# A change to a kernel

A Trainium2 kernel in Tile for eight cores. Each change is traced through the code before it is run; then its result is given, and at the end why.

## The inputs

From the reference program:

~~~python
kernel_name = 'mk_xattn_ffn_d1_seqx_r4_bb728b'
~~~

The reference program's inputs, by name, type and shape, before any split over the cores:

~~~text
x: bfloat16 [8, 512, 256]
ctx_1024: bfloat16 [8, 64, 256]
L0_xattn_w1: bfloat16 [256, 1024]
L0_xattn_b1: bfloat16 [1024]
L0_xattn_w2: bfloat16 [1024, 256]
L0_xattn_b2: bfloat16 [256]
L0_xattn_g1: bfloat16 [256]
L0_xattn_beta1: bfloat16 [256]
L0_xattn_g2: bfloat16 [256]
L0_xattn_beta2: bfloat16 [256]
L0_xattn_g3: bfloat16 [256]
L0_xattn_beta3: bfloat16 [256]
L0_ffn_w_gate: bfloat16 [704, 256]
L0_ffn_w_up: bfloat16 [704, 256]
L0_ffn_w_down: bfloat16 [256, 704]
~~~

## The kernel

This version passes the check below.

~~~python
import concourse.bass as bass
import concourse.tile as tile
from concourse import mybir
from concourse.masks import make_identity
from contextlib import nullcontext
dt = mybir.dt
F32, BF, FH, I32, I16 = dt.float32, dt.bfloat16, dt.float16, dt.int32, dt.int16
A = mybir.AluOpType
AF = mybir.ActivationFunctionType
AX = mybir.AxisListType
EPS = 1e-5
ALL = [list(range(8))]
def input_shard_spec():
    ax = ("core_a", "core_b", "hbm")
    return {
        "x": (ax, None, None),
        "ctx_1024": (ax, None, None),
        "L0_ffn_w_gate": (ax, None),
        "L0_ffn_w_up": (ax, None),
        "L0_ffn_w_down": ("core_a", ("core_b", "hbm")),
    }
def kernel(tc, ins, outs):
    nc = tc.nc
    out = outs[0]
    V, S, P, T = nc.vector, nc.scalar, nc.gpsimd, nc.tensor
    p_ = lambda n: "L0_xattn_" + n
    NT = 4
    GR = [(0, 1), (2, 3)]
    with (
        tc.tile_pool(name="sb", bufs=1) as sb,
        tc.tile_pool(name="wk", bufs=3) as wk,
        tc.tile_pool(name="psS", bufs=3, space=bass.MemoryType.PSUM) as psS,
        tc.tile_pool(name="psT", bufs=1, space=bass.MemoryType.PSUM) as psT,
        tc.tile_pool(name="psH", bufs=1, space=bass.MemoryType.PSUM) as psH,
        tc.tile_pool(name="psZ", bufs=2, space=bass.MemoryType.PSUM) as psZ,
        tc.tile_pool(name="psW", bufs=1, space=bass.MemoryType.PSUM) as psW,
    ):
        def st(shape, d, name):
            return sb.tile(shape, d, name=name)
        def wt(shape, d, tag):
            return wk.tile(shape, d, name=tag, tag=tag)
        x01 = [st([128, 256], BF, f"x{t}") for t in range(2)]
        x23 = st([128, 2, 256], BF, "x23")
        nc.sync.dma_start(out=x01[0][:], in_=ins["x"][0, 0:128, :])
        nc.scalar.dma_start(out=x01[1][:], in_=ins["x"][0, 128:256, :])
        S.preload_act_table_set("natural_log_exp_and_others")
        nc.sync.dma_start(out=x23[:], in_=ins["x"][0, 256:512, :].rearrange("(t p) d -> p t d", p=128))
        xt = [x01[0][:], x01[1][:], x23[:, 0, :], x23[:, 1, :]]
        z = st([65, 256], BF, "z")
        nc.sync.dma_start(out=z[0:64, :], in_=ins["ctx_1024"][0, :, :])
        vecs = st([16, 128], BF, "vecs")
        for i, n in enumerate(("beta1", "g1", "beta2", "g2")):
            nc.sync.dma_start(out=vecs[2 * i:2 * i + 2, :], in_=ins[p_(n)][:].rearrange("(c p) -> c p", p=128))
        nc.sync.dma_start(out=vecs[8:16, :], in_=ins[p_("b1")][:].rearrange("(c p) -> c p", p=128))
        gb = {}
        for n in ("g1", "g2", "beta2", "b2", "g3", "beta3"):
            gb[n] = st([128, 256], BF, "bc_" + n)
            if n == "g2":
                wgu = st([88, 2, 256], BF, "wgu")
                nc.sync.dma_start(out=wgu[:, 0, :], in_=ins["L0_ffn_w_gate"][:, :])
                nc.sync.dma_start(out=wgu[:, 1, :], in_=ins["L0_ffn_w_up"][:, :])
                wdn = st([128, 176], BF, "wdn")
                nc.sync.dma_start(out=wdn[:], in_=ins["L0_ffn_w_down"][:, :])
            nc.sync.dma_start(out=gb[n][:], in_=ins[p_(n)][:].partition_broadcast(128))
        nc.sync.dma_start(out=z[64:65, :], in_=ins[p_("beta1")][:].unsqueeze(0))
        w1 = st([128, 2, 1024], BF, "w1")
        nc.sync.dma_start(out=w1[:], in_=ins[p_("w1")][:, :].rearrange("(c p) f -> p c f", p=128))
        w2 = st([128, 8, 256], BF, "w2")
        nc.sync.dma_start(out=w2[:], in_=ins[p_("w2")][:, :].rearrange("(c p) f -> p c f", p=128))
        idf = st([128, 128], F32, "idf")
        make_identity(nc, idf[:])
        idh = st([128, 128], FH, "idh")
        P.tensor_copy(idh[:], idf[:])
        idb = st([128, 128], BF, "idb")
        P.tensor_copy(idb[:], idf[:])
        warm = st([128, 256], FH, "warm")
        P.memset(warm[:], 0.0)
        mask = st([128, 128], FH, "mask")
        P.memset(mask[:], 0.0)
        P.affine_select(out=mask[:], in_=mask[:], compare_op=A.is_ge, fill=-30000.0, base=0,
                        pattern=[[-1, 128]], channel_multiplier=1)
        onesh = st([1, 128], FH, "onesh")
        P.memset(onesh[:], 1.0)
        mhalf = st([128, 1], F32, "mhalf")
        P.memset(mhalf[:], -0.5)
        import math
        lneps = st([128, 1], F32, "lneps")
        V.memset(lneps[:], math.log(1e-12))
        epsc = st([128, 1], F32, "epsc")
        V.memset(epsc[:], EPS)
        dsend = st([128, 2, 128], BF, "dsend")
        P.memset(dsend[:], 0.0)
        def stats(src, nm):
            b6 = st([128, 6], F32, f"b6_{nm}")
            V.bn_stats(out=b6[:], in_=src)
            mv = st([128, 2], F32, f"mv_{nm}")
            V.bn_aggr(out=mv[:], in_=b6[:])
            return mv
        last_act, last_sq, last_vrelu = [None], [None], [None]
        def ln_act(src, nm, eps):
            mv = stats(src, nm)
            lv = st([128, 1], F32, f"lv_{nm}")
            S.activation(out=lv[:], in_=mv[:, 1:2], func=AF.Ln, bias=eps, scale=1.0)
            r = st([128, 1], F32, f"r_{nm}")
            last_act[0] = S.activation(out=r[:], in_=lv[:], func=AF.Exp, scale=-0.5)
            return mv, lv, r
        def neg_mean_r(mv, r, nm):
            nmr = st([128, 1], F32, f"nmr_{nm}")
            P.tensor_scalar(out=nmr[:], in0=mv[:, 0:1], scalar1=r[:], scalar2=-1.0, op0=A.mult, op1=A.mult)
            return nmr
        last_pow, last_exp, last_relu = [None], [None], [None]
        def rstd_pow(var, scale, nm, eng=None):
            ve = st([128, 1], F32, f"ve_{nm}")
            (eng or V).tensor_scalar(out=ve[:], in0=var, scalar1=scale, scalar2=EPS, op0=A.mult, op1=A.add)
            r = st([128, 1], F32, f"r_{nm}")
            last_pow[0] = P.tensor_tensor(out=r[:], in0=ve[:], in1=mhalf[:], op=A.pow)
            return ve, r
        q_add, marks = {}, {}
        def quant_tail(v, nm, np_, shape, sc_view, o_view, fp32, halves=False, after=None):
            e = wt([np_] + shape, F32 if fp32 else FH, f"e_{nm[0]}")
            if fp32:
                V.tensor_scalar(out=e[:].bitcast(I32), in0=v[:].bitcast(I32), scalar1=0x7F800000, scalar2=None, op0=A.bitwise_and)
            cuts = [slice(0, 8), slice(8, 16)] if halves else [slice(0, shape[0])]
            if not fp32:
                for c in cuts:
                    with tc.issue_after(after.ins) if after else nullcontext():
                        V.tensor_scalar(out=e[:, c].bitcast(I16), in0=v[:, c].bitcast(I16), scalar1=0x7C00, scalar2=None, op0=A.bitwise_and)
            m = wt([np_] + shape, FH, f"m_{nm[0]}")
            q = wt([np_] + shape, FH, f"q_{nm[0]}")
            for c in cuts:
                V.tensor_scalar(out=m[:, c], in0=e[:, c], scalar1=1.0, scalar2=768.0, op0=A.max, op1=A.mult)
            for c in cuts:
                q_add[nm] = V.tensor_tensor(out=q[:, c], in0=v[:, c], in1=m[:, c], op=A.add)
            for c in cuts:
                V.tensor_tensor(out=q[:, c], in0=q[:, c], in1=m[:, c], op=A.subtract)
                marks["q", nm] = V.tensor_tensor(out=o_view[:, c], in0=q[:, c], in1=sc_view[:, c], op=A.mult)
        def wquant(w3, nm, np_, nb, o_view):
            am = st([np_, nb], F32, f"am_{nm}")
            V.tensor_reduce(out=am[:], in_=w3, op=A.max, axis=AX.X, apply_absolute_value=True)
            sc = st([np_, nb], F32, f"sc_{nm}")
            V.tensor_scalar(out=sc[:], in0=am[:], scalar1=1.0 / 6.0, scalar2=1e-12, op0=A.mult, op1=A.max)
            iv = st([np_, nb], F32, f"iv_{nm}")
            V.reciprocal(out=iv[:], in_=sc[:])
            V.tensor_scalar(out=iv[:], in0=iv[:], scalar1=1.0 - 2.0 ** -12, scalar2=None, op0=A.mult)
            v = st([np_, nb, 16], F32, f"v_{nm}")
            V.tensor_tensor(out=v[:], in0=w3, in1=iv[:].unsqueeze(2).to_broadcast([np_, nb, 16]), op=A.mult)
            quant_tail(v, nm, np_, [nb, 16], sc[:].unsqueeze(2).to_broadcast([np_, nb, 16]), o_view, True)
        gall = st([128, 8, 2, 2, 88], FH, "gall")
        dall = st([128, 8, 2, 128], BF, "dall")
        def gate_up_weights():
            wq = st([88, 2, 16, 16], FH, "wq")
            for g in range(2):
                wquant(wgu[:, g, :].rearrange("p (b j) -> p b j", j=16), f"gu{g}", 88, 16,
                       wq[:, g].rearrange("p j b -> p b j"))
            gsend = st([128, 2, 2, 88], FH, "gsend")
            tp = psT.tile([128, 2, 2, 88], FH, name="T", tag="T")
            for c in range(2):
                for g in range(2):
                    T.transpose(tp[:, c, g, :], wq[:, g, 8 * c:8 * c + 8, :].rearrange("p j b -> p (j b)"), idh[0:88, 0:88])
            S.copy(out=gsend[:], in_=tp[:])
            with tc.collective(replica_groups=ALL, shared_outs=[gall[:]], sems=1) as cc:
                cc.remote_dma_broadcast_einops(gall[:].rearrange("p r c g f -> p r (c g f)"), gsend[:].rearrange("p c g f -> p (c g f)"),
                                               remote_sem=cc.sems[0], repeat="R p f -> S p R f")
                cc.wait_inc(cc.sems[0], 16, acquire=[gall[:]])
        def down_weights():
            wdq = st([128, 16, 11], BF, "wdq")
            wquant(wdn[:].rearrange("p (b j) -> p b j", j=16), "dn", 128, 11, wdq[:].rearrange("p j b -> p b j"))
            tp = psT.tile([88, 2, 128], BF, name="T", tag="T")
            for s in range(2):
                T.transpose(tp[:, s, :], wdq[:, 8 * s:8 * s + 8, :].rearrange("p j b -> p (j b)"), idb[:])
            S.copy(out=dsend[0:88], in_=tp[:])
            with tc.collective(replica_groups=ALL, shared_outs=[dall[:]], sems=1) as cc:
                cc.remote_dma_broadcast_einops(dall[:].rearrange("p r s f -> p r (s f)"), dsend[:].rearrange("p s f -> p (s f)"),
                                               remote_sem=cc.sems[0], repeat="R p f -> S p R f")
                cc.wait_inc(cc.sems[0], 16, acquire=[dall[:]])
        y0h, xb = [None] * NT, [None] * NT
        sd0, ev0 = [None] * NT, [None] * NT
        yT = st([128, 2, 512], FH, "yT")
        for t in range(NT):
            mv, lv, r = ln_act(xt[t], f"a{t}", epsc[:])
            y0h[t] = st([128, 256], FH, f"y0h{t}")
            V.tensor_scalar(out=y0h[t][:], in0=xt[t], scalar1=mv[:, 0:1], scalar2=r[:], op0=A.subtract, op1=A.mult)
            pool_, tag_ = ((psT, "T"), (psH, "H"))[t % 2]
            tp = pool_.tile([128, 2, 128], FH, name=tag_, tag=tag_)
            for c in range(2):
                T.transpose(tp[:, c, :], y0h[t][:, c * 128:(c + 1) * 128], idh[:])
            if t == 0:
                V.tensor_scalar(out=yT[:, :, 0:128], in0=tp[:], scalar1=0.25, scalar2=None, op0=A.mult)
            else:
                S.mul(out=yT[:, :, t * 128:(t + 1) * 128], in_=tp[:], mul=0.25)
            sd0[t] = st([128, 1], F32, f"sd0_{t}")
            S.activation(out=sd0[t][:], in_=lv[:], func=AF.Exp, scale=0.5)
            ev0[t] = st([128, 1], F32, f"ev0_{t}")
            P.tensor_scalar(out=ev0[t][:], in0=mv[:, 1:2], scalar1=EPS, scalar2=EPS, op0=A.add, op1=A.mult)
        def prep():
            tp = psH.tile([128, 16], BF, name="H", tag="H")
            T.transpose(tp[:], vecs[:], idb[0:16, 0:16])
            vT = st([128, 16], F32, "vT")
            S.copy(out=vT[:], in_=tp[:])
            vTb = st([128, 16], BF, "vTb")
            S.copy(out=vTb[:], in_=tp[:])
            tp = psH.tile([128, 2, 64], BF, name="H", tag="H")
            for c in range(2):
                T.transpose(tp[:, c, :], z[0:64, c * 128:(c + 1) * 128], idb[0:64, 0:64])
            zT = st([128, 2, 64], BF, "zT")
            S.copy(out=zT[:], in_=tp[:])
            zg = st([128, 2, 64], FH, "zg")
            for c in range(2):
                P.tensor_scalar(out=zg[:, c], in0=zT[:, c], scalar1=vT[:, 2 + c:3 + c], scalar2=1.0 / 16, op0=A.mult, op1=A.mult)
            bzp = psH.tile([1, 64], F32, name="H", tag="H")
            for c in range(2):
                T.matmul(bzp, lhsT=vTb[:, c:c + 1], rhs=zT[:, c, :], start=c == 0, stop=c == 1)
            bz = st([1, 64], FH, "bz")
            S.mul(out=bz[:], in_=bzp, mul=1.0 / 16)
            return vT, vTb, zg, bz
        zz = [None] * NT
        nT1 = [st([128, 2, 128], FH, f"nT1_{t}") for t in range(NT)]
        nT2 = [st([128, 2, 256], FH, f"nT2_{g}") for g in range(2)]
        def ztile(t, st_):
            if st_ == "E" and t == 0:
                zt = psS.tile([128, 256], F32, name="S", tag="S")
                return zt[:]
            zt = psZ.tile([128, 256], F32, name="Z", tag="Z")
            return zt[:]
        red, prs, rss = [None] * NT, [None] * NT, [None] * NT
        def self_scores(t):
            n = (t + 1) * 128
            sp = psS.tile([128, 512], F32, name="S", tag="S")
            for c in range(2):
                T.matmul(sp[:, 0:n], lhsT=yT[:, c, t * 128:(t + 1) * 128], rhs=yT[:, c, 0:n], start=c == 0, stop=False)
            T.matmul(sp[:, n - 128:n], lhsT=idh[:], rhs=mask[:], start=False, stop=True)
            nm = st([128, 1], F32, f"nm{t}")
            red[t] = V.tensor_reduce(out=nm[:], in_=sp[:, 0:n], op=A.max, axis=AX.X, negate=True)
            pr = prs[t] = st([128, 512], FH, f"pr{t}")
            rs = rss[t] = st([128, 1], F32, f"rs{t}")
            S.activation(out=pr[:, 0:n], in_=sp[:, 0:n], func=AF.Exp, bias=nm[:], scale=1.0, accum_out=rs[:])
            V.reciprocal(out=rs[:], in_=rs[:])
        def self_values(t):
            n = (t + 1) * 128
            pr, rs = prs[t], rss[t]
            dg = st([128, 128], FH, f"dg{t}")
            V.tensor_scalar(out=dg[:], in0=idh[:], scalar1=sd0[t][:], scalar2=rs[:], op0=A.mult, op1=A.mult)
            pp = psS.tile([128, 512], F32, name="S", tag="S")
            for k in range(t + 1):
                T.matmul(pp[:, k * 128:(k + 1) * 128], lhsT=pr[:, k * 128:(k + 1) * 128], rhs=dg[:], start=True, stop=True)
            pT = st([128, 512], FH, f"pT{t}")
            S.copy(out=pT[:, 0:n], in_=pp[:, 0:n])
            zp = zz[t] = ztile(t, "B")
            T.matmul(zp, lhsT=idb[:], rhs=xt[t], start=True, stop=False)
            for k in range(t + 1):
                T.matmul(zp, lhsT=pT[:, k * 128:(k + 1) * 128], rhs=y0h[k][:], start=False, stop=k == t)
        def ln_apply(t, nm, eps, gamma, beta, tdst):
            mv, lv, r = ln_act(zz[t], f"{nm}{t}", eps)
            nf = st([128, 256], F32, f"n_{nm}{t}")
            if t < 2:
                marks[f"n{nm}", t] = V.tensor_scalar(out=nf[:], in0=zz[t], scalar1=mv[:, 0:1], scalar2=r[:], op0=A.subtract, op1=A.mult)
            else:
                nmean = st([128, 1], F32, f"nmean_{nm}{t}")
                V.tensor_scalar(out=nmean[:], in0=mv[:, 0:1], scalar1=-1.0, scalar2=None, op0=A.mult)
                nmr = st([128, 1], F32, f"nmr_{nm}{t}")
                S.activation(out=nmr[:], in_=nmean[:], func=AF.Copy, scale=r[:])
                S.activation(out=nf[:], in_=zz[t], func=AF.Identity, bias=nmr[:], scale=r[:])
            tp = psT.tile([128, 2, 128], F32, name="T", tag="T")
            for c in range(2):
                T.transpose(tp[:, c, :], nf[:, c * 128:(c + 1) * 128], idf[:])
            S.copy(out=tdst, in_=tp[:])
            y = st([128, 256], F32, f"y_{nm}{t}")
            P.tensor_tensor(out=y[:], in0=nf[:], in1=gamma[:], op=A.mult)
            if beta is not None:
                P.tensor_tensor(out=y[:], in0=y[:], in1=beta[:], op=A.add)
            return y
        y1 = [None] * NT
        def lnb(t):
            y1[t] = ln_apply(t, "b", ev0[t][:], gb["g1"], None, nT1[t][:])
        def add_residual(zp, y, nm):
            zs = st([128, 256], F32, f"zs_{nm}")
            V.tensor_tensor(out=zs[:], in0=zp, in1=y[:], op=A.add)
            return zs[:]
        cpT = [st([65, 128], FH, f"cpT{t}") for t in range(NT)]
        for t in range(NT):
            P.memset(cpT[t][64:65, :], 1.0)
        cpr = [None] * NT
        def cross_scores(t):
            sp = psH.tile([128, 64], F32, name="H", tag="H")
            for c in range(2):
                T.matmul(sp[:], lhsT=nT1[t][:, c, :], rhs=zg[:, c, :], start=c == 0, stop=False)
            T.matmul(sp[:], lhsT=onesh[:], rhs=bz[:], start=False, stop=True)
            nm = st([128, 1], F32, f"cnm{t}")
            V.tensor_reduce(out=nm[:], in_=sp[:], op=A.max, axis=AX.X, negate=True)
            pr = cpr[t] = st([128, 64], FH, f"cpr{t}")
            rs = st([128, 1], F32, f"crs{t}")
            S.activation(out=pr[:], in_=sp[:], func=AF.Exp, bias=nm[:], scale=1.0, accum_out=rs[:])
            V.reciprocal(out=rs[:], in_=rs[:])
            V.tensor_scalar(out=pr[:], in0=pr[:], scalar1=rs[:], scalar2=None, op0=A.mult)
        def cross_values(t):
            tp = psH.tile([64, 128], FH, name="H", tag="H")
            T.transpose(tp[:], cpr[t][:], idh[:])
            V.tensor_copy(cpT[t][0:64, :], tp[:])
            zp = ztile(t, "D")
            if t < 2:
                T.matmul(zp, lhsT=cpT[t][:], rhs=z[:], start=True, stop=True)
                zz[t] = add_residual(zp, y1[t], f"d{t}")
            else:
                T.matmul(zp, lhsT=cpT[t][:], rhs=z[:], start=True, stop=False)
                T.matmul(zp, lhsT=idf[:], rhs=y1[t][:], start=False, stop=True)
                zz[t] = zp
        y2 = [None] * NT
        bb2 = st([128, 256], F32, "bb2")
        P.tensor_tensor(out=bb2[:], in0=gb["beta2"][:], in1=gb["b2"][:], op=A.add)
        def lnd(t):
            y2[t] = ln_apply(t, "d", epsc[:], gb["g2"], bb2, nT2[t // 2][:, :, (t % 2) * 128:(t % 2) * 128 + 128])
        b1t = st([128, 8], F32, "b1t")
        w1g = st([128, 2, 1024], FH, "w1g")
        def ffn_prep():
            b1p = psS.tile([128, 8], F32, name="S", tag="S")
            for f in range(8):
                for c in range(2):
                    T.matmul(b1p[:, f:f + 1], lhsT=w1[:, c, f * 128:(f + 1) * 128], rhs=vTb[:, 4 + c:5 + c], start=c == 0, stop=c == 1)
            V.tensor_tensor(out=b1t[:], in0=b1p[:], in1=vT[:, 8:16], op=A.add)
            for c in range(2):
                with tc.issue_after(marks["nb", 1].ins):
                    V.tensor_scalar(out=w1g[:, c], in0=w1[:, c], scalar1=vT[:, 6 + c:7 + c], scalar2=None, op0=A.mult)
        for t in range(NT):
            xb[t] = st([128, 256], F32, f"xb{t}")
            P.tensor_tensor(out=xb[t][:], in0=xt[t], in1=gb["beta3"][:], op=A.add)
        x1, xsum = [None] * NT, [None] * NT
        h1s = [st([128, 8, 256], FH, f"h1_{gi}") for gi in range(2)]
        def ffn_up(gi):
            h1 = h1s[gi]
            for f in range(8):
                hp = psS.tile([128, 256], F32, name="S", tag="S")
                for c in range(2):
                    T.matmul(hp[:], lhsT=w1g[:, c, f * 128:(f + 1) * 128], rhs=nT2[gi][:, c, :], start=c == 0, stop=c == 1)
                if gi == 0 and f % 2 == 1:
                    last_vrelu[0] = V.tensor_scalar(out=h1[:, f], in0=hp[:], scalar1=b1t[:, f:f + 1], scalar2=0.0, op0=A.add, op1=A.max)
                else:
                    last_relu[0] = S.activation(out=h1[:, f], in_=hp[:], func=AF.Relu, bias=b1t[:, f:f + 1], scale=1.0)
        def ffn_down(t):
            h1 = h1s[t // 2]
            zp = ztile(t, "E")
            for f in range(8):
                if f == 4:
                    T.matmul(zp, lhsT=idf[:], rhs=y2[t][:], start=False, stop=False)
                T.matmul(zp, lhsT=h1[:, f, (t % 2) * 128:(t % 2) * 128 + 128], rhs=w2[:, f, :], start=f == 0, stop=f == 7)
            if t < 2:
                mv, _, r = ln_act(zp, f"e{t}", epsc[:])
                last_exp[0] = last_act[0]
            else:
                mv = stats(zp, f"e{t}")
                _, r = rstd_pow(mv[:, 1:2], 1.0, f"e{t}")
            x1[t] = st([128, 256], F32, f"x1_{t}")
            xsum[t] = st([128, 1], F32, f"xsum{t}")
            if t < 2:
                V.scalar_tensor_tensor(out=x1[t][:], in0=zp, scalar=mv[:, 0:1], in1=gb["g3"][:], op0=A.subtract, op1=A.mult)
                marks["x1", t] = V.scalar_tensor_tensor(out=x1[t][:], in0=x1[t][:], scalar=r[:], in1=xb[t][:], op0=A.mult, op1=A.add, accum_out=xsum[t][:])
            else:
                nmr = st([128, 1], F32, f"nmr_e{t}")
                P.tensor_scalar(out=nmr[:], in0=mv[:, 0:1], scalar1=r[:], scalar2=-1.0, op0=A.mult, op1=A.mult)
                S.activation(out=x1[t][:], in_=zp, func=AF.Identity, bias=nmr[:], scale=r[:])
                P.tensor_tensor(out=x1[t][:], in0=x1[t][:], in1=gb["g3"][:], op=A.mult)
                marks["x1", t] = P.tensor_tensor(out=x1[t][:], in0=x1[t][:], in1=xb[t][:], op=A.add)
                junk = wt([128, 256], F32, "sq")
                S.activation(out=junk[:], in_=x1[t][:], func=AF.Copy, accum_out=xsum[t][:])
        xqT, xqs = [None] * NT, [None] * NT
        def xquant(t):
            nmean = st([128, 1], F32, f"nmeang{t}")
            (V if t < 2 else P).tensor_scalar(out=nmean[:], in0=xsum[t][:], scalar1=-1.0 / 256, scalar2=None, op0=A.mult)
            xc = st([128, 16, 16], F32, f"xc{t}")
            if t < 2:
                V.tensor_scalar(out=xc[:].rearrange("p b j -> p (b j)"), in0=x1[t][:], scalar1=nmean[:], scalar2=None, op0=A.add)
            else:
                S.activation(out=xc[:].rearrange("p b j -> p (b j)"), in_=x1[t][:], func=AF.Identity, bias=nmean[:], scale=1.0)
            var = st([128, 1], F32, f"varg{t}")
            sq = wt([128, 256], F32, "sq")
            last_sq[0] = S.activation(out=sq[:], in_=x1[t][:], func=AF.Square, bias=nmean[:], scale=1.0, accum_out=var[:])
            am = st([128, 16], F32, f"xam{t}")
            V.tensor_reduce(out=am[:], in_=xc[:], op=A.max, axis=AX.X, apply_absolute_value=True)
            fl = st([128, 1], F32, f"fl_{t}")
            sc = st([128, 16], F32, f"xsc{t}")
            iv = st([128, 16], F32, f"xiv{t}")
            sch = st([128, 16], FH, f"xsch{t}")
            if t < 2:
                ve = st([128, 1], F32, f"ve_g{t}")
                V.tensor_scalar(out=ve[:], in0=var[:], scalar1=36.0 / 256, scalar2=36.0 * EPS, op0=A.mult, op1=A.add)
                r6 = st([128, 1], F32, f"r6_{t}")
                P.tensor_tensor(out=r6[:], in0=ve[:], in1=mhalf[:], op=A.pow)
                V.tensor_scalar(out=sc[:], in0=am[:], scalar1=r6[:], scalar2=1e-12, op0=A.mult, op1=A.max)
                V.reciprocal(out=iv[:], in_=sc[:])
                V.tensor_scalar(out=iv[:], in0=iv[:], scalar1=r6[:], scalar2=6.0, op0=A.mult, op1=A.mult)
                P.tensor_copy(sch[:], sc[:])
            else:
                ve, r = rstd_pow(var[:], 1.0 / 256, f"g{t}", P if t > 1 else V)
                P.tensor_scalar(out=fl[:], in0=ve[:], scalar1=r[:], scalar2=1e-12, op0=A.mult, op1=A.mult)
                with tc.issue_after(q_add[f"x{t - 1}"].ins) if t in (1, 3) else nullcontext():
                    V.tensor_scalar(out=sc[:], in0=am[:], scalar1=1.0 / 6.0, scalar2=fl[:], op0=A.mult, op1=A.max)
                V.reciprocal(out=iv[:], in_=sc[:])
                if t == 1:
                    P.tensor_scalar(out=sch[:], in0=sc[:], scalar1=r[:], scalar2=None, op0=A.mult)
                else:
                    S.activation(out=sch[:], in_=sc[:], func=AF.Copy, scale=r[:])
            v = st([128, 16, 16], F32, f"xv{t}")
            V.tensor_tensor(out=v[:].rearrange("p j b -> p b j"), in0=xc[:], in1=iv[:].unsqueeze(2).to_broadcast([128, 16, 16]), op=A.mult)
            xq = xqs[t] = st([128, 16, 16], FH, f"xq{t}")
            quant_tail(v, f"x{t}", 128, [16, 16], sch[:].unsqueeze(1).to_broadcast([128, 16, 16]), xq[:], True)
        def xtrans(t):
            xq = xqs[t]
            tp = psT.tile([128, 2, 128], FH, name="T", tag="T")
            for c in range(2):
                T.transpose(tp[:, c, :], xq[:, 8 * c:8 * c + 8, :].rearrange("p j b -> p (j b)"), idh[:])
            xqT[t] = st([128, 2, 128], FH, f"xqT{t}")
            if t == 0:
                V.tensor_copy(xqT[t][:], tp[:])
            else:
                S.copy(out=xqT[t][:], in_=tp[:])
        hs = [None] * NT
        def gate_up(t):
            h = hs[t] = st([128, 16, 44], F32, f"h{t}")
            for hh in range(2):
                gp = psS.tile([128, 352], F32, name="S", tag="S")
                up = psS.tile([128, 352], F32, name="S", tag="S")
                for c in range(2):
                    T.matmul(gp[:], lhsT=xqT[t][:, c, :], rhs=gall[:, 4 * hh:4 * hh + 4, c, 0, :], start=c == 0, stop=c == 1)
                for c in range(2):
                    marks["up", t] = T.matmul(up[:], lhsT=xqT[t][:, c, :], rhs=gall[:, 4 * hh:4 * hh + 4, c, 1, :], start=c == 0, stop=c == 1)
                sg = wt([128, 16, 11, 2], F32, f"sg{hh}")
                S.activation(out=sg[:], in_=gp[:].rearrange("p (q b j) -> p j b q", j=16, q=2), func=AF.Silu)
                hv = h[:].rearrange("p j (b q) -> p j b q", q=4)[:, :, :, 2 * hh:2 * hh + 2]
                uv = up[:].rearrange("p (q b j) -> p j b q", j=16, q=2)
                with tc.issue_after(marks["hv", 2].ins) if t == 3 else nullcontext():
                    V.tensor_tensor(out=hv, in0=uv, in1=sg[:], op=A.mult)
        wu = psW.tile([128, 256], F32, name="W", tag="W")
        hqs, vs = [None] * NT, [None] * NT
        hsc = [None] * NT
        hams = [None] * NT
        def hq_max(t):
            am = hams[t] = st([128, 44], F32, f"am_h{t}")
            marks["am", t] = V.tensor_reduce(out=am[:], in_=hs[t][:].rearrange("p j b -> p b j"), op=A.max, axis=AX.X,
                                             apply_absolute_value=True)
        def hq_scale(t):
            h, am = hs[t], hams[t]
            sc = st([128, 44], F32, f"sc_h{t}")
            V.tensor_scalar(out=sc[:], in0=am[:], scalar1=1.0 / 6.0, scalar2=1e-12, op0=A.mult, op1=A.max)
            iv = st([128, 44], F32, f"iv_h{t}")
            V.reciprocal(out=iv[:], in_=sc[:])
            v = vs[t] = wt([128, 16, 44], FH, "hv")
            with tc.issue_after(marks["q", "h2"].ins) if t == 3 else nullcontext():
                k = (0, 16, 6, 5)[t]
                if k:
                    P.tensor_tensor(out=v[:, 0:k], in0=h[:, 0:k], in1=iv[:].unsqueeze(1).to_broadcast([128, k, 44]), op=A.mult)
                for a, b in ((5, 8), (8, 16)) if t == 3 else ((k, 16),):
                    if a < b:
                        marks["hv", t] = V.tensor_tensor(out=v[:, a:b], in0=h[:, a:b], in1=iv[:].unsqueeze(1).to_broadcast([128, b - a, 44]), op=A.mult)
            hsc[t] = st([128, 44], BF, f"sch_h{t}")
            P.tensor_copy(hsc[t][:], sc[:])
        def hq_quant(t, after=None):
            hqs[t] = st([128, 16, 44], BF, f"hq{t}")
            quant_tail(vs[t], f"h{t}", 128, [16, 44], hsc[t][:].unsqueeze(1).to_broadcast([128, 16, 44]), hqs[t][:], False,
                       halves=t == 3, after=after)
        hTs = [None] * NT
        def down_transpose(t):
            hT = hTs[t] = st([88, 2, 4, 128], BF, f"hT{t}")
            flat = hqs[t][:].rearrange("p j b -> p (j b)")
            if t < 2:
                tp = psH.tile([88, 2, 4, 128], BF, name="H", tag="H")
                tps = [tp[:, 0], tp[:, 1]]
            else:
                t0 = psT.tile([88, 4, 128], BF, name="T", tag="T")
                t1 = (psS.tile([88, 4, 128], BF, name="S", tag="S") if t == 3 else
                      psH.tile([88, 4, 128], BF, name="H", tag="H"))
                tps = [t0[:], t1[:]]
            for s in range(2):
                for qf in range(4):
                    T.transpose(tps[s][:, qf, :], flat[:, 352 * s + qf:352 * (s + 1):4], idb[:])
            if t < 1:
                S.copy(out=hT[:], in_=tp[:])
            elif t < 3:
                for s in range(2):
                    S.copy(out=hT[:, s], in_=tps[s])
            else:
                V.tensor_copy(hT[:, 0], tps[0])
                S.copy(out=hT[:, 1, 0:2], in_=tps[1][:, 0:2])
                V.tensor_copy(hT[:, 1, 2:4], tps[1][:, 2:4])
        def down_split(t, dst):
            hT = hTs[t]
            zps = [psZ.tile([128, 128], F32, name="Z", tag="Z") for _ in range(2)]
            for s, hh in ((0, 0), (0, 1), (1, 0), (1, 1)):
                for qf in range(4):
                    T.matmul(zps[hh][:], lhsT=hT[:, s, qf, :], rhs=dall[0:88, 4 * hh + qf, s], start=(qf == 0 and s == 0),
                             stop=(qf == 3 and s == 1))
                if s == 1:
                    c = slice(128 * hh, 128 * hh + 128)
                    V.tensor_tensor(out=dst[:, c], in0=zps[hh][:], in1=x1[t][:, c], op=A.add)
        def down(t, dst):
            hT = hTs[t]
            zp = ztile(t, "H")
            for s in range(2):
                if s == 1 and t < 2:
                    T.matmul(zp, lhsT=idf[:], rhs=x1[t][:], start=False, stop=False)
                for qf in range(4):
                    T.matmul(zp, lhsT=hT[:, s, qf, :], rhs=dall[0:88].rearrange("p (h q) s d -> p q s h d", h=2)[:, qf, s],
                             start=(qf == 0 and s == 0), stop=(qf == 3 and s == 1))
            if t < 2:
                S.copy(out=dst, in_=zp)
            else:
                V.tensor_tensor(out=dst, in0=zp, in1=x1[t][:], op=A.add)
        CUT = [[slice(0, 256)]] * 3 + [[slice(0, 128), slice(128, 256)]]
        sends = [st([128, 256], BF, f"send{t}") for t in range(NT)]
        everys = [st([128, 8, 256], BF, f"every{t}") for t in range(NT)]
        def ship(cc, t):
            with tc.issue_after(marks["up", t + 2].ins) if t == 1 else nullcontext():
                (down_split if t == 3 else down)(t, sends[t][:])
            for k, c in enumerate(CUT[t]):
                cc.remote_dma_broadcast_einops(everys[t][:, :, c], sends[t][:, c], remote_sem=cc.sems[t + k], repeat="R p f -> S p R f")
        def store(cc, t):
            for k, c in enumerate(CUT[t]):
                cc.wait_inc(cc.sems[t + k], 16, acquire=[everys[t][:, :, c]])
            nc.sync.dma_start(out=out[:, t * 128:(t + 1) * 128, :].rearrange("r p d -> p r d"), in_=everys[t][:])
        self_scores(0)
        self_scores(1)
        vT, vTb, zg, bz = prep()
        self_values(0)
        self_scores(2)
        lnb(0)
        self_values(1)
        lnb(1)
        cross_scores(0)
        self_values(2)
        self_scores(3)
        cross_scores(1)
        lnb(2)
        cross_values(0)
        self_values(3)
        lnd(0)
        cross_values(1)
        lnd(1)
        lnb(3)
        ffn_prep()
        cross_scores(2)
        cross_scores(3)
        cross_values(2)
        with tc.issue_after(marks["nb", 1].ins):
            gate_up_weights()
        ffn_up(0)
        lnd(2)
        cross_values(3)
        ffn_down(0)
        xquant(0)
        lnd(3)
        ffn_down(1)
        with tc.issue_after(last_vrelu[0].ins):
            down_weights()
        xtrans(0)
        xquant(1)
        xtrans(1)
        with tc.issue_after(last_sq[0].ins):
            S.preload_act_table_set("silu_and_others")
        ffn_up(1)
        gate_up(0)
        ffn_down(2)
        hq_max(0)
        hq_scale(0)
        gate_up(1)
        hq_quant(0)
        ffn_down(3)
        xquant(2)
        xtrans(2)
        hq_max(1)
        hq_scale(1)
        xquant(3)
        xtrans(3)
        with tc.collective(replica_groups=ALL, shared_outs=[everys[t][:, :, c] for t in range(NT) for c in CUT[t]], sems=5) as cc:
            down_transpose(0)
            hq_quant(1, q_add["x3"])
            gate_up(2)
            ship(cc, 0)
            hq_max(2)
            hq_scale(2)
            down_transpose(1)
            hq_quant(2)
            gate_up(3)
            ship(cc, 1)
            store(cc, 0)
            hq_max(3)
            hq_scale(3)
            down_transpose(2)
            hq_quant(3)
            down_transpose(3)
            ship(cc, 2)
            store(cc, 1)
            ship(cc, 3)
            store(cc, 2)
            store(cc, 3)
        def keep_warm(n, rhs, np_=128):
            for _ in range(n):
                T.matmul(wu[:], lhsT=(idh if rhs.dtype == FH else idb)[0:np_, :], rhs=rhs, start=True, stop=True)
        cols = lambda a, p: a.rearrange(p)
        keep_warm(60, warm[:])
        keep_warm(6, h1s[0][:, 7, :])
        keep_warm(10, nT2[1][:, 0, :])
        keep_warm(4, cols(xqT[0][:], "p c f -> p (c f)"))
        flat = lambda a: a.rearrange("p j b -> p (j b)")[:, 0:256]
        flat = lambda a: a.rearrange("p j b -> p (j b)")[:, 0:256]
        keep_warm(36, cols(xqT[1][:], "p c f -> p (c f)"))
        keep_warm(10, flat(hqs[0][:]))
        keep_warm(6, cols(xqT[2][:], "p c f -> p (c f)"))
        keep_warm(10, cols(xqT[3][:], "p c f -> p (c f)"))
        keep_warm(12, flat(hqs[1][:]))
        keep_warm(6, flat(hqs[2][:]))
~~~

## The check

Each version is built for the chip and then run in the instruction-level simulator with its race detector on. The run must end, and the outputs must be finite and agree with the reference within bounds. A version can fail by a data race, a semaphore race, a deadlock, NaN or inf, wrong values, a read of memory that it has not written, or a refusal by the build. The simulator fills memory that was never written with NaN and refuses most reads of bytes that still belong to an earlier tile. Tile gives a tile its slot at its first write; tiles of one tag take their slots in the order in which the code first writes them, while other ready work may be reordered; a deadlock over slots is found when the kernel is built.

## Change 1, to the kernel above

~~~diff
--- before.py
+++ after.py
@@ -354,11 +354,8 @@
                 V.scalar_tensor_tensor(out=x1[t][:], in0=zp, scalar=mv[:, 0:1], in1=gb["g3"][:], op0=A.subtract, op1=A.mult)
                 marks["x1", t] = V.scalar_tensor_tensor(out=x1[t][:], in0=x1[t][:], scalar=r[:], in1=xb[t][:], op0=A.mult, op1=A.add, accum_out=xsum[t][:])
             else:
-                nmr = st([128, 1], F32, f"nmr_e{t}")
-                P.tensor_scalar(out=nmr[:], in0=mv[:, 0:1], scalar1=r[:], scalar2=-1.0, op0=A.mult, op1=A.mult)
-                S.activation(out=x1[t][:], in_=zp, func=AF.Identity, bias=nmr[:], scale=r[:])
-                P.tensor_tensor(out=x1[t][:], in0=x1[t][:], in1=gb["g3"][:], op=A.mult)
-                marks["x1", t] = P.tensor_tensor(out=x1[t][:], in0=x1[t][:], in1=xb[t][:], op=A.add)
+                V.scalar_tensor_tensor(out=x1[t][:], in0=zp, scalar=mv[:, 0:1], in1=gb["g3"][:], op0=A.subtract, op1=A.mult)
+                marks["x1", t] = P.scalar_tensor_tensor(out=x1[t][:], in0=x1[t][:], scalar=r[:], in1=xb[t][:], op0=A.mult, op1=A.add)
                 junk = wt([128, 256], F32, "sq")
                 S.activation(out=junk[:], in_=x1[t][:], func=AF.Copy, accum_out=xsum[t][:])
         xqT, xqs = [None] * NT, [None] * NT
~~~

### Trace

1. There is one hunk, in the `else` branch of `ffn_down`, so it runs only for t = 2 and t = 3.
   - Removed: the tile `nmr_e{t}`, its P `tensor_scalar`, the S `Identity` activation that read `zp`, and two P `tensor_tensor` ops (times g3, plus xb).
   - Added: a V `scalar_tensor_tensor` from `zp`, `mv[:, 0:1]` and `gb["g3"]` into `x1[t]`.
   - Added: a P `scalar_tensor_tensor` in place on `x1[t]` with `r` and `xb[t]`.
   - Kept: the `junk` tile of tag "sq" and its S Copy with `accum_out=xsum[t]`. No collective, semaphore count or pool changes.

2. Is the arithmetic the same? Before, bias was -mean·r and scale was r, giving (zp − mean)·r, then ·g3, then + xb. Now the V op gives (zp − mean)·g3, and the P op gives that times r plus xb. The products commute, so only fp32 rounding differs. The t < 2 branch already uses this operand order: `op0=A.subtract, op1=A.mult`, then `op0=A.mult, op1=A.add`. The values agree.

3. Who writes each operand before it is read? `mv = stats(zp, f"e{t}")` writes mean and variance on V. `_, r = rstd_pow(mv[:, 1:2], 1.0, f"e{t}")` writes `r` through the P pow. `gb["g3"]` comes from its DMA at the start, and `xb[t]` from the early P add over all four t. `x1[t]` is allocated by `x1[t] = st(...)`, and its first write is the full-width V op. `xsum[t]` is still written by the S Copy, so leaving out `accum_out` on the P op leaves nothing unwritten. `xquant(2)` and `xquant(3)` read `xsum` after that.

4. Does the V op break a PSUM rule? For t = 2, `ztile(2, "E")` takes a psZ slot, because only t == 0 goes to psS; t = 3 does the same. The tile is [128, 256] fp32, 1 KiB in a bank. The V op has one PSUM tensor (`zp`), one SBUF bf16 tensor (g3) and an SBUF pointer scalar. The Trainium skill's PSUM page allows VectorE at most one tensor input from PSUM and does not count pointer scalars, so one tensor is within the limit. It starts at partition 0 throughout.

5. Does the P op touch PSUM, which GpSimd cannot reach? Its inputs are `x1[t]`, `r` and `xb[t]`, all from `st`, hence SBUF in pool `sb`; its output is SBUF as well. The source and destination are the same bytes with identical patterns, so each element is read before its own write. Both scalar and tensors are fp32.

6. Does GpSimd accept this instruction form? The printed code uses P for `tensor_scalar` with a pointer scalar (`scalar1=r[:]`) and for two-tensor `tensor_tensor` with mult and add, but uses `scalar_tensor_tensor` only on V. The Trainium skill does not say whether the Pool engine takes it; its stated bar is PSUM operands, which step 5 excludes. No printed line refuses it, but this point remains unproved.

7. Is something left unordered by the removed ops? `x1[t]` now goes V write, P read and write, S Copy read, then the S readers in `xquant` and the V adds in `down` and `down_split`. All are tracked tile accesses, so the V→P and P→S edges come from the dependency tracking. On P, the pow that makes `r` is followed by an op reading it over the same partitions; that is also a tracked read after write.

8. Can slots deadlock? `zp` was last read by S and is now last read by the V op, which waits on V's stats and the matmul. Nothing in that chain waits on a later psZ tile. For t = 2, V reads `zp` after `bn_aggr`, frees the slot, and t = 3 or `down(0, …)` may take it. Tag "sq" has 3 buffers with its order unchanged: junk 2, sq 2, junk 3, sq 3.

9. Could `issue_after` close a cycle through the new V op? `marks["x1", t]` is read by no `issue_after`. The V op for t = 3 precedes `q_add["x3"]`, which orders the mask ops of `hq_quant(1, …)`; those are not ancestors of `ffn_down(3)`, which needs `h1s[1]`, `y2[3]` and w2. The edge points forward only.

10. Space shrinks by two [128, 1] tiles. `P` and `V` are the names bound at the top of `kernel`.

11. Weighing: values, order, slots and PSUM rules all close. The riskiest new access is the P `scalar_tensor_tensor` on `x1[t]`; its SBUF-only operands close the known bar, while a build refusal for the engine remains a possibility. The forecast is that the version passes.

Verdict before the run: it passes the check (chance of passing: 62 in 100).

### Result

The version was refused by the build.

~~~text
ValueError: I-931: Engine Pool is invalid for TensorScalarPtr instruction. Must be DVE. A scalar_tensor_tensor runs only on the Vector engine (DVE), and the compiler refuses the program. Use nc.vector.scalar_tensor_tensor
~~~

## Trying a fix

The message says that a `scalar_tensor_tensor`, built as TensorScalarPtr, was given to engine Pool and runs only on DVE. `P` is `nc.gpsimd`, and the change's second added line, `marks["x1", t] = P.scalar_tensor_tensor(...)`, is the only such call on `P`; the other three calls are on `V`. Step 6 raised this question and left it open; SBUF-only operands do not help, because the refusal concerns the engine. The repair has to apply `r` and `xb[t]` either on an engine that takes the fused form or with separate calls. Moving this call to `V` keeps the fusion, whereas a `P.tensor_scalar` with a `P.tensor_tensor` would split it again. The first added line is already on `V` and stays.

~~~diff
--- before.py
+++ after.py
@@ -356,5 +356,5 @@
             else:
                 V.scalar_tensor_tensor(out=x1[t][:], in0=zp, scalar=mv[:, 0:1], in1=gb["g3"][:], op0=A.subtract, op1=A.mult)
-                marks["x1", t] = P.scalar_tensor_tensor(out=x1[t][:], in0=x1[t][:], scalar=r[:], in1=xb[t][:], op0=A.mult, op1=A.add)
+                marks["x1", t] = V.scalar_tensor_tensor(out=x1[t][:], in0=x1[t][:], scalar=r[:], in1=xb[t][:], op0=A.mult, op1=A.add)
                 junk = wt([128, 256], F32, "sq")
                 S.activation(out=junk[:], in_=x1[t][:], func=AF.Copy, accum_out=xsum[t][:])
~~~

The t < 2 branch already runs this call on `V` with the same shapes and dtypes, so the engine is accepted. The new dependency is V waiting for the Pool pow that writes `r`; that pow needs only V's earlier statistics, so no cycle arises. No tile, slot or semaphore count changes, and `xsum[t]` is still written by the S Copy. A second fault hidden by the build refusal is the remaining risk, and it looks small. Chance of passing: 93 in 100.

The patched version passed the check.

The run confirms that the second call is accepted on `V` and that no second fault shows in the check; the patched version was not run on a chip. The patch cures the fault and keeps both fused calls. It gives up Pool's share of this step, so V now does both. The forecast's "needs only V's earlier statistics" is inexact: the pow also reads `ve`, from a V `tensor_scalar`, and `mhalf`, which `P.memset` fills.

## Why change 1 failed

The rule that decides the case is that a `scalar_tensor_tensor` is legal on the Vector engine only, whatever its operands, shapes or order. It comes from the build's message. Before the change both such calls were on `V`, and the `else` branch used S to apply the mean and `r` to `zp`, with separate Pool `tensor_tensor` calls for `gb["g3"]` and `xb[t]`, so Pool never got the fused form.

On a chip. The build refuses this version, so no program exists and nothing reaches a chip.

The trace in hindsight. Step 6 reached the deciding point and did not settle it. It asked the right question, "Does GpSimd accept this instruction form?", and noted that the printed code uses `scalar_tensor_tensor` only on V. It then left it with "No printed line refuses it, but this point remains unproved". Step 11 is where the forecast went wrong: it set the SBUF-only operands against an open question about the engine and forecast a pass.

The printed code gave a hint, not a proof. In the kernel before the change, Pool gets `tensor_scalar`, `tensor_tensor`, `tensor_copy`, `memset` and `affine_select`, and its multiply and add with two tensors were spelled as separate calls. That should have weighed more towards a refusal by the build.

Step 8 also gives a wrong order for tag "sq": `ffn_down(3)` is written before `xquant(2)`, so the code writes sq 0, sq 1, junk 2, junk 3, sq 2, sq 3. The change leaves that order as it was, so the slip has no part in the refusal. Steps 2, 4 and 5, on values and PSUM rules, hold. The patched version passed with the new V call from `zp` unchanged.

To carry over. When a change moves an instruction form to another engine, check that the form itself is legal there, apart from its operands; a `scalar_tensor_tensor` belongs on the Vector engine only, and SBUF-only operands do not make it legal on Pool.
